# A change to a kernel

A Trainium2 kernel in raw Bass. Each change is traced through the code before it is run; then its result is given, and at the end why.

## The inputs

From the reference program:

~~~python
kernel_name = 'mk_adaln_ffn_d4_seqx_r4_3e25c4'
~~~

The reference program's inputs, by name, type and shape:

~~~text
x: float32 [4, 512, 256]
cond_8: float32 [4, 8]
L0_cond_W_up: float32 [8, 512, 256]
L0_cond_b_up: float32 [8, 512]
L0_cond_W_gate: float32 [8, 512, 256]
L0_cond_b_gate: float32 [8, 512]
L0_cond_W_down: float32 [8, 256, 512]
L0_cond_b_down: float32 [8, 256]
L0_ffn_sim_matrix: float32 [256, 16]
L0_ffn_gates: float32 [16]
L0_ffn_q_proj: float32 [16, 256, 64]
L0_ffn_k_proj: float32 [16, 256, 64]
L0_ffn_v_proj: float32 [16, 256, 64]
L0_ffn_o_proj: float32 [16, 64, 256]
L1_cond_weight: float32 [8, 256, 256]
L1_cond_mask: float32 [256, 256]
L1_cond_bias: float32 [256]
L1_ffn_router_W: float32 [256, 15]
L1_ffn_router_b: float32 [15]
L1_ffn_sW1: float32 [256, 256]
L1_ffn_sb1: float32 [256]
L1_ffn_sW2: float32 [256, 256]
L1_ffn_sb2: float32 [256]
L1_ffn_eW1: float32 [15, 256, 256]
L1_ffn_eb1: float32 [15, 256]
L1_ffn_eW2: float32 [15, 256, 256]
L1_ffn_eb2: float32 [15, 256]
L2_cond_W_base: float32 [256, 256]
L2_cond_b_base: float32 [256]
L2_cond_As: float32 [8, 16, 256]
L2_cond_Bs: float32 [8, 256, 16]
L2_ffn_w_router: float32 [256]
L2_ffn_W1: float32 [256, 1024]
L2_ffn_b1: float32 [1024]
L2_ffn_W2: float32 [1024, 256]
L2_ffn_b2: float32 [256]
L3_cond_skill_gate: float32 [8, 256, 1024]
L3_cond_skill_up: float32 [8, 256, 1024]
L3_cond_skill_down: float32 [8, 1024, 256]
L3_cond_shared_gate: float32 [256, 1024]
L3_cond_shared_up: float32 [256, 1024]
L3_cond_shared_down: float32 [1024, 256]
L3_ffn_gamma1: float32 [256]
L3_ffn_Wq: float32 [256, 256]
L3_ffn_bq: float32 [256]
L3_ffn_Wdown: float32 [256, 64]
L3_ffn_bdown: float32 [64]
L3_ffn_Wup: float32 [64, 512]
L3_ffn_bup: float32 [512]
L3_ffn_Wo: float32 [256, 256]
L3_ffn_bo: float32 [256]
L3_ffn_gamma2: float32 [256]
L3_ffn_Wg: float32 [256, 8]
L3_ffn_bg: float32 [8]
L3_ffn_We: float32 [8, 256, 256]
~~~

## The kernel

This version passes the check below. Parts that the changes do not touch are left out, as marked.

~~~python
from contextlib import ExitStack
import numpy as np
import concourse.bass as bass
from concourse import mybir
ALU = mybir.AluOpType
ACT = mybir.ActivationFunctionType
AX = mybir.AxisListType
F32 = mybir.dt.float32
F32R = mybir.dt.float32r
U32 = mybir.dt.uint32
P = 128
BATCH, T, D = 4, 512, 256
KD = D // P
NT = T // P
# ... lines 15 to 18 left out
QKV = 3 * HD0
# ... lines 20 to 25 left out
HEADS, HD3, L3LAT, E3 = 16, 16, 64, 8
HQ = HEADS // 4
EPS3 = 1e-6
CW, CWE = 1536, 1024
RAW_SLOTS, RAW1_SLOTS, W_SLOTS, W3_SLOTS = 2, 4, 4, 3
PREP_COND, PREP_STEPS = 10, 29
PRIME = 2
# ... lines 33 to 39 left out
CHUNKS = C_L2 + L2_CHUNKS
WIDTHS = ([1024] * 6 + [1536] * 4 + [1024] * 3) * PAIRS + [1024] * TILES1 + [CW2] * L2_CHUNKS
ACT_SPLIT = [C_PAIR * it + c for it in range(PAIRS) for c in range(C_L0C + 2, C_QKV + 2)] + [
    *range(C_L1, CHUNKS)]
Y_LAG = 5
ZERO_SP = 8
TILES3, HID3 = 24, 3
CHUNKS3 = TILES3 // 2
# ... lines 48 to 54 stand in the diff
    c = {6: 0, 9: 1, 14: 2, 17: 3}.get(i)
    return None if b < 2 or c is None else 2 + 4 * (b - 2) + c
class Signal:
    def __init__(self, sem, per_pair, step=1, prime=0):
        self.sem, self.per_pair, self.step, self.prime = sem, per_pair, step, prime
# ... lines 60 to 62 left out
def build(nc, A):
    with ExitStack() as ctx:
        def sb(name, shape, dt=F32):
            return ctx.enter_context(nc.sbuf_tensor(name, shape, dt))
        def sig(name, per_pair, step=1, prime=0):
            return Signal(ctx.enter_context(nc.semaphore(name)), per_pair, step, prime)
# ... lines 69 to 72 left out
        def B(u, i):
            return bank[4 * u + i]
        U = range(2)
        xT = [sb(f"xT{b}", [P, KD, T]) for b in range(BATCH)]
        x_hi = [sb(f"x_hi{u}", [P, KD, T], F32R) for u in U]
        x_lo = [sb(f"x_lo{u}", [P, KD, T], F32R) for u in U]
        h_hi = [sb(f"h_hi{u}", [P, KD, T], F32R) for u in U]
        h_lo = [sb(f"h_lo{u}", [P, KD, T], F32R) for u in U]
        hid_hi = [sb(f"hid_hi{u}", [P, 4, T], F32R) for u in U]
        hid_lo = [sb(f"hid_lo{u}", [P, 4, T], F32R) for u in U]
        F = [sb(f"F{u}", [P, 2, T]) for u in U]
        acc = [sb(f"acc{u}", [P, NT, D]) for u in U]
        G = [sb(f"G{u}", [P, 4 * T]) for u in U]
        base = [sb(f"base{u}", [P, KD, T]) for u in U]
        VW = sb("VW", [P, 2, NT * HEADS * 32])
        raw = [sb(f"raw{i}", [P, CW]) for i in range(RAW_SLOTS)]
        w_hi = [sb(f"w_hi{i}", [P, CW], F32R) for i in range(W3_SLOTS)]
        w_lo = [sb(f"w_lo{i}", [P, CW], F32R) for i in range(W3_SLOTS)]
# ... lines 91 to 95 left out
        K = sb("K", [P, 2176])
        mask1, causal, before = K[:, 0:KD * D], K[:, 512:512 + T], K[:, 1024:1024 + 384 + T]
        b2rows = K[0:E1, 1920:1920 + D]
        raw_s = K[:, 0:CWE]
        ident = sb("ident", [P, P])
        ones = sb("ones", [P, P])
        vecs = sb("vecs", [P, A["vecs"].shape[1]])
        rows = sb("rows", [P, A["rows"].shape[1]])
        NS = A["small"].shape[1]
        small = base[0][:, 0, 0:NS]
        sm_hi = sb("sm_hi", [P, NS], F32R)
        sm_lo = sb("sm_lo", [P, NS], F32R)
        def s2(name, shape, dt=F32):
            return [sb(f"{name}{u}", shape, dt) for u in U]
        lg, pe_, mk, fb, rw = (s2(n, [P, NT, 16]) for n in ("lg", "pexp", "mk", "fb", "rw"))
# ... lines 111 to 113 left out
        st = s2("st", [P, 8, NT])
# ... lines 115 to 131 left out
        V, R, S = A["VEC"], A["ROW"], A["SMALL"]
        def vec(name, m):
            return vecs[:, V[name] + m:V[name] + m + 1]
        def row(name, n):
            return rows[:, R[name]:R[name] + n]
        def small_at(t, name, k, n):
            return t[:, S[name] + k * n:S[name] + (k + 1) * n]
# ... lines 139 to 147 left out
        out_written = sig("out_written", 1, 16)
        l1w_in = sig("l1w_in", 0, 16)
        raw_in = [sig(f"raw_in{i}", 0, 16) for i in range(RAW1_SLOTS)]
        w_hi_ready = sig("w_hi_ready", 0)
        w_hi_act = sig("w_hi_act", 0)
        w_ready = sig("w_ready", 0, prime=PRIME)
# ... lines 154 to 187 left out
        s_in, s_hi, s_ready = (sig("s_in", 0, 16), sig("s_hi", 0), sig("s_ready", 0))
        d3_step = sig("d3_step", TILES3)
        lat_pad = sig("lat_pad", 0)
        base_ready = sig("base_ready", 2)
        ss1, nrm1, rs1, nrm2, rs2 = (sig(n, 1) for n in ("ss1", "nrm1", "rs1", "nrm2", "rs2"))
        rsbc_ready, n3_hi, n3_h = (sig(n, 1) for n in ("rsbc_ready", "n3_hi", "n3_h"))
        n3_F = sig("n3_F", 2)
        q3_ready, q3_sb = (sig(n, 2) for n in ("q3_ready", "q3_sb"))
# ... lines 196 to 201 stand in the diff
        l1_logits, sc_ready = sig_then("l1_logits", 2, "sc_ready", 1)
        l1_exp_in, sc_sb = sig_then("l1_exp_in", 2, "sc_sb", 1)
        l1_exp, sel_ready = sig_then("l1_exp", 2, "sel_ready", 1)
        l1_mask, sig_exp = sig_then("l1_mask", 2, "sig_exp", 1)
# ... lines 206 to 217 left out
        l0_h_hi, kv3_sb = sig_then("l0_h_hi", 4, "kv3_sb", 4)
        l0_sq, sq1 = sig_then("l0_sq", 4, "sq1", 2)
        l0_h, sq2 = sig_then("l0_h", 4, "sq2", 2)
        l0_logits, l3_logits = sig_then("l0_logits", 2, "l3_logits", 1)
        l0_exp_in, l3_exp_in = sig_then("l0_exp_in", 2, "l3_exp_in", 1)
        l0_exp, l3_exp = sig_then("l0_exp", 2, "l3_exp", 1)
        l0_norm, l3_gate = sig_then("l0_norm", 2, "l3_gate", 1)
        l0_rw, base_x = sig_then("l0_rw", 2, "base_x", 1)
        qkv_ready, we_ready = sig_then("qkv_ready", 64, "we_ready", 16)
        qkv_half, we_half = sig_then("qkv_half", 64, "we_half", 16)
        qkv_done, we_done = sig_then("qkv_done", 64, "we_done", 16)
        s0_ready, prod_dve = sig_then("s0_ready", 8, "prod_dve", 16)
        s0_masked, sum_dve = sig_then("s0_masked", 8, "sum_dve", 16)
        s0_max, prod_pool = sig_then("s0_max", 8, "prod_pool", 16)
        s0_p, sum_pool = sig_then("s0_p", 8, "sum_pool", 16)
        mixed, att3_in = sig_then("mixed", 16, "att3_in", 1)
        mixT_ready, o3T_ready = sig_then("mixT_ready", 16, "o3T_ready", 2)
        mix_hi, o3_hi = sig_then("mix_hi", 16, "o3_hi", 2)
        mix_lo, o3_lo = sig_then("mix_lo", 16, "o3_lo", 2)
        s0_pT, att3_exp = sig_then("s0_pT", 8, "att3_exp", 1)
        s0_pT_sb, att3 = sig_then("s0_pT_sb", 8, "att3", 1)
        o0_ready, wo_ready = sig_then("o0_ready", 8, "wo_ready", 2)
        att0, x1_ready = sig_then("att0", 8, "x1_ready", 2)
# ... lines 241 to 258 left out
        prod3 = [quarter3(G[0][:, 1024 * j:1024 * j + 1024]) for j in U]
        prod3_pool = [quarter3(VW[:, 1, 1024 * j:1024 * j + 1024]) for j in U]
        lat_p = [hid_hi[0][:, HID3, :], hid_lo[0][:, HID3, :]]
        l3_hi = hid_hi[1][:].rearrange("p k n -> p (k n)")
        l3_lo = hid_lo[1][:].rearrange("p k n -> p (k n)")
        def special(s):
# ... lines 265 to 273 stand in the diff
        ysb = [F[i % 2][:, i // 2, :] for i in range(4)]
        vrows = VW[:].rearrange("p a (r d) -> p (a r) d", d=D)
        def grow(u, t, j):
            r = TOP1 * t + j
            return vrows[:, r, :] if u == 0 else vrows[:, 12 + r, :] if r < 4 else acc[r // 4 - 1][:, r % 4, :]
        raw1 = [raw[0][:], raw[1][:], VW[:, 0, 0:CW], VW[:, 1, 0:CW]]
        raw1_turns = (TILES1 + RAW1_SLOTS - RAW_SLOTS) // RAW1_SLOTS
        def raw_turn(g):
            if g < C_L1:
                return g // RAW_SLOTS + 1
            return C_L1 // RAW_SLOTS + raw1_turns + (g - C_L1 - TILES1) // RAW_SLOTS + 1
# ... lines 285 to 296 left out
        def tok(t):
            return slice(t * P, (t + 1) * P)
        def mm3(out, sh, sl, mh, ml, first, last, begin=False):
            i = nc.tensor.matmul(out, sh, mh, start=first, stop=False)
            if begin:
                i.then_inc(w_begun.sem, 1)
            nc.tensor.matmul(out, sh, ml, start=False, stop=False)
# ... lines 304 to 309 stand in the diff
            hs, shape = slice(HQ * quarter, HQ * quarter + HQ), [P, HQ, 16, 16]
            if phase == "scores":
                a = q3[w][:, t, hs, :].unsqueeze(2).broadcast_to(shape)
                b = kv3[:, t, 0:D].rearrange("p (g d) -> p g d", d=HD3).unsqueeze(1).broadcast_to(shape)
# ... lines 314 to 319 left out
        def _(sp):
# ... lines 321 to 381 left out
            def dense(n, b):
                if n % CHUNKS3 == 0:
                    for j in U:
                        top3[j] = sp.value_load(cidx[0:1, b:b + 1, j:j + 1], min_val=0, max_val=COND - 1)
                j, c = EXPERTS3[n % CHUNKS3 // 4], n % 4
                sp.wait_ge(*w_ready(0, CHUNKS + n + 1 - RAW_SLOTS))
# ... lines 388 to 398 stand in the diff
            load_special(0)
            dense(2, 0)
            for b in range(BATCH + 2):
                for i in range(TILES3):
                    n = CHUNKS3 * b + (i + 5) // 2
                    if i % 2 == 1 and n < CHUNKS3 * BATCH:
                        dense(n, n // CHUNKS3)
# ... lines 406 to 415 stand in the diff
            pool.sem_inc(w_ready.sem, PRIME)
            pool.tensor_copy(sm_hi[:], small).then_inc(prep_pool.sem, 1)
            pool.wait_ge(prep_pool.sem, 1)
            pool.tensor_tensor(sm_lo[:], small, sm_hi[:].bitcast(F32), ALU.subtract).then_inc(prep_pool.sem, 1)
            hi_made = [0]
            def split(g):
                s, n = g % W_SLOTS, A["widths"][g]
                if g in ACT_SPLIT:
                    pool.wait_ge(*w_hi_act(0, ACT_SPLIT.index(g) + 1))
                    pool.wait_ge(*w_ready(0, g))
# ... lines 426 to 467 left out
            def dense_lo(n):
                pool.wait_ge(*d3_hi(0, n + 1))
                pool.sem_inc(passed.sem, 1)
                nc.gpsimd.tensor_tensor(w_lo[n % W3_SLOTS][:], raw[n % 2][:], w_hi[n % W3_SLOTS][:].bitcast(F32),
                                        ALU.subtract).then_inc(w_ready.sem, 1)
# ... lines 473 to 479 stand in the diff
                                        ALU.subtract).then_inc(x3_lo.sem, 1)
            def half_sweep(q, h):
                phase, t, k = half3(h)
                if phase == "scores":
                    pool.wait_ge(*q3_sb(q, t // 2 + 1))
                    pool.wait_ge(*kv3_sb(q, t + 1))
                else:
                    pool.wait_ge(*att3(q, 1))
                if h >= 2:
                    pool.wait_ge(*sum_pool(q, h - 1))
                elif q >= 1:
                    pool.wait_ge(*sum_pool(q - 1, 15 + h))
                product3(nc.gpsimd, prod3_pool[h % 2], 2 + k, q % 2, phase, t).then_inc(prod_pool.sem, 1)
            x_lo3(0)
# ... lines 494 to 500 stand in the diff
                    if i % 2 == 0 and 2 <= n < CHUNKS3 * BATCH:
                        dense_lo(n)
                    for h in range(16):
                        if HALF_SLOT[h] == i and 0 <= q < BATCH:
                            half_sweep(q, h)
                        if HALF_SLOT[h] == i + TILES3 and 0 <= p < BATCH:
                            half_sweep(p, h)
                    if special_at(b, i) is not None:
                        special_lo(special_at(b, i))
                    if i == 6 and 1 <= b < BATCH - 1:
                        x_lo3(b + 1)
                    if i == 15 and p >= 0:
                        pool.wait_ge(*g2_h(p, 2))
# ... lines 514 to 519 stand in the diff
            pe.sem_inc(w_begun.sem, PRIME)
            pe.wait_ge(prep.sem, PREP_COND + 1)
            for k in range(KD):
                mm = nc.tensor.matmul(bank[0][:, 0:E0], ones[:], simn[:, k, :], start=k == 0, stop=k == KD - 1)
            mm.then_inc(prep_pe.sem, 1)
            pe.wait_ge(prep.sem, PREP_STEPS)
            def weights(g):
                pe.wait_ge(*w_ready(0, g + 1))
                return w_hi[g % W_SLOTS], w_lo[g % W_SLOTS]
            for it in range(PAIRS):
                g0 = C_PAIR * it
                for cc in range(2):
                    for u in U:
                        if cc == 0:
                            pe.wait_ge(*x_pair(it, u + 1))
                        wh, wl = weights(g0 + C_L0C + 2 * cc + u)
# ... lines 536 to 545 left out
                for u in U:
                    wh, wl = weights(g0 + C_L0C + 4 + u)
# ... lines 548 to 565 left out
                for g in range(8):
                    wh, wl = weights(g0 + C_QKV + g // 2)
# ... lines 568 to 829 left out
            def l3_up(b, i):
                g, ml = TILES3 * b + i, i % 2
                n = g // 2
                pe.wait_ge(*w_ready(0, CHUNKS + n + 1))
                if i == 0:
                    pe.wait_ge(*x3_lo(b, 1))
                wh, wl = w_hi[n % W3_SLOTS], w_lo[n % W3_SLOTS]
                for kind, ready, free in ((0, g3_ready, g3_gelu), (1, u3_ready, g3_hid)):
                    if g >= 2:
                        pe.wait_ge(*free(0, g - 1))
                    else:
                        pe.wait_ge(*wbc_sb(2 + ml, 1))
                    for k in range(KD):
                        cols = slice(512 * kind + D * k + P * ml, 512 * kind + D * k + P * ml + P)
                        mm = mm3(PB[ml][kind][:], wh[:, cols], wl[:, cols], x_hi[b % 2][:, k, :], x_lo[b % 2][:, k, :],
                                 k == 0, k == KD - 1)
                    mm.then_inc(ready.sem, 1)
            def l3_down(g):
                b, i, ml, n = g // TILES3, g % TILES3, g % 2, g // 2
                wh, wl = w_hi[n % W3_SLOTS], w_lo[n % W3_SLOTS]
                pe.wait_ge(*g3_hid(0, g + 1))
                if i == 0 and b < 2:
                    pe.wait_ge(*x2_done(2 + b, 1))
                elif i == 0 and b == 2:
                    pe.wait_ge(*kv3_sb(0, 4))
                elif i == 0:
                    pe.wait_ge(*x_final(b - 3, 2))
                for m in range(KD):
                    cols = slice(1024 + D * ml + P * m, 1024 + D * ml + P * m + P)
                    mm = mm3(B(b % 2, 2 + m)[:], wh[:, cols], wl[:, cols], hid_hi[0][:, g % HID3, :],
                             hid_lo[0][:, g % HID3, :], i == 0, i == TILES3 - 1)
                mm.then_inc(d3_step.sem, 1)
# ... lines 862 to 867 left out
            def queries(w, tp, dst):
                for t in (2 * tp, 2 * tp + 1):
                    for k in range(KD):
                        cols = slice(D * k, D * k + D)
                        mm = mm3(dst[:, D * (t % 2):D * (t % 2) + D], h_hi[w][:, k, tok(t)], h_lo[w][:, k, tok(t)],
                                 l3_hi[:, cols], l3_lo[:, cols], k == 0, k == KD - 1)
                mm.then_inc(q3_ready.sem, 1)
            def keys_values(t, dst):
                cols = slice(640, 640 + 2 * D)
                mm3(dst[:], lat_p[0][:, tok(t)], lat_p[1][:, tok(t)], l3_hi[:, cols], l3_lo[:, cols],
                    True, True).then_inc(kv3_ready.sem, 1)
# ... lines 879 to 915 left out
            def finish3(p, i, x, y):
# ... lines 917 to 953 left out
            def experts3(p, j, dst):
                w, c, t = p % 2, j // 4, j % 4
                _, wh, wl = special(2 + c)
                if t == 0:
                    pe.wait_ge(*s_ready(0, 2 + 4 * p + c + 1))
                if j == 0 and p < BATCH - 1:
                    pe.wait_ge(*kv3_sb(p + 1, 4))
                elif j == 1:
                    pe.wait_ge(*l3_exp_in(p, 1))
                elif j >= 2:
                    pe.wait_ge(*we_done(p, j - 1))
                for k in range(KD):
                    cols = slice(512 * k, 512 * k + 512)
# ... lines 967 to 985 stand in the diff
                              (before, "before"), (mask1, "mask1")):
                act.dma_start(dst, A[name]).then_inc(const_in.sem, 16)
            act.wait_ge(const_in.sem, 16 * 9)
            act.wait_ge(prep.sem, PREP_COND)
            nc.scalar.activation(cexp[:], cexp[:], ACT.Exp).then_inc(prep_act.sem, 1)
            nc.scalar.activation(sg[:], row("gates", E0), ACT.Exp, scale=-1.0).then_inc(prep_act.sem, 1)
            act.wait_ge(prep_pe.sem, 1)
            nc.scalar.activation(cs, bank[0][:, 0:E0], ACT.Sqrt).then_inc(prep_act.sem, 1)
            for b in range(BATCH):
                act.dma_start(xT[b][:], A["x"][b]).then_inc(x_in[b].sem, 16)
            nc.scalar.activation(zeros, mask1, ACT.Copy, scale=0.0).then_inc(zeros_made.sem, 1)
# ... lines 997 to 1132 left out
            for b in range(BATCH):
                u = b % 2
                for m in range(8):
# ... lines 1136 to 1159 left out
                    if m == 5:
                        act.wait_ge(*sel_ready(b, 1))
                        nc.scalar.activation(st[u][:, 6, :], st[u][:, 3, :], ACT.Exp,
                                             scale=-1.0).then_inc(sig_exp.sem, 1)
                act.wait_ge(*wbc_ready(b, 1))
                nc.scalar.activation(G[u][:, T:2 * T], B(u, 0)[:], ACT.Copy).then_inc(wbc_sb.sem, 1)
            def dense_hi(n):
                act.wait_ge(*raw_in[n % 2](0, raw_turn(CHUNKS + n)))
                if n < W3_SLOTS:
                    act.wait_ge(*f2_down(BATCH - 1, 2 * n + 2))
                else:
                    act.wait_ge(*d3_step(0, 2 * (n + 1 - W3_SLOTS)))
                nc.scalar.activation(w_hi[n % W3_SLOTS][:], raw[n % 2][:], ACT.Copy).then_inc(d3_hi.sem, 1)
# ... lines 1173 to 1186 stand in the diff
                act.wait_ge(*kv3_ready(q, t + 1))
                nc.scalar.activation(kv3[:, t, :], src[:], ACT.Copy).then_inc(kv3_sb.sem, 1)
            def attention3_before(q, i, x, y):
                w = q % 2
                if i == 2:
                    act.wait_ge(*d3_step(q, TILES3))
                    if q >= 2:
                        act.wait_ge(*out_written(0, q - 1))
                    for m in range(KD):
                        nc.scalar.activation(F[w][:, m, :], (x, y)[m][:], ACT.Square).then_inc(sq1.sem, 1)
# ... lines 1197 to 1212 left out
            def attention3_after(q, i):
                w = q % 2
                if i == 4:
                    act.wait_ge(*n3_F(q, 2))
                    nc.scalar.activation(h_hi[w][:], F[w][:], ACT.Copy).then_inc(n3_hi.sem, 1)
                if i == 19:
                    act.wait_ge(*att3_in(q, 1))
                    nc.scalar.activation(att3_p[w], att3_p[w], ACT.Exp,
                                         scale=float(HD3) ** -0.5).then_inc(att3_exp.sem, 1)
            def finish3_before(p, i, x, y):
                w = p % 2
                if i == 5:
                    for m in range(KD):
                        act.wait_ge(*o3T_ready(p, m + 1))
                        nc.scalar.activation(h_hi[w][:, m, :], (x, y)[m][:], ACT.Copy).then_inc(o3_hi.sem, 1)
                if i == 11:
                    act.wait_ge(*l3_logits(p, 1))
                    root(st[w][:, 1, :], y[:, 0:NT]).then_inc(nrm2.sem, 1)
            def finish3_after(p, i):
                w = p % 2
                if i == 7:
                    act.wait_ge(*x1_ready(p, 2))
                    for m in range(KD):
                        nc.scalar.activation(h_hi[w][:, m, :], base[w][:, m, :], ACT.Identity,
                                             scale=vec("gamma2", m)).then_inc(g2_hi.sem, 1)
                    for m in range(KD):
                        nc.scalar.activation(F[w][:, m, :], base[w][:, m, :], ACT.Square).then_inc(sq2.sem, 1)
# ... lines 1240 to 1246 stand in the diff
                    g, n = TILES3 * b + i, CHUNKS3 * b + i // 2 + 1
                    if 0 <= q < BATCH:
                        attention3_before(q, i, x, y)
                    if 0 <= p < BATCH:
                        finish3_before(p, i, x, y)
# ... lines 1252 to 1254 left out
                    if b < BATCH:
# ... lines 1256 to 1262 left out
                        if g >= HID3:
                            act.wait_ge(*d3_step(0, g + 1 - HID3))
                        elif g == 0:
                            act.wait_ge(*f2_down(BATCH - 2, 8))
                        nc.scalar.activation(hid_hi[0][:, g % HID3, :], PB[g % 2][1][:], ACT.Copy).then_inc(g3_hi.sem, 1)
                    if next_chunk and b > 0:
                        dense_hi(n)
                    if 0 <= q < BATCH:
                        attention3_after(q, i)
                    if 0 <= p < BATCH:
                        finish3_after(p, i)
                    if special_at(b, i) is not None:
# ... lines 1275 to 1280 stand in the diff
            done = [0]
            def prepare(ins):
                done[0] += 1
                ins.then_inc(prep.sem, 1)
                dve.wait_ge(prep.sem, done[0])
# ... lines 1286 to 1313 left out
            at = slice(S["sim"], S["sim"] + KD * E0)
# ... lines 1315 to 1319 left out
            for it in range(PAIRS):
# ... lines 1321 to 1591 left out
                for u in U:
                    dve.wait_ge(*sh_out(it, u + 1))
                    for m in range(KD):
                        ins = v.tensor_tensor(xT[2 * it + u][:, m, :], xT[2 * it + u][:, m, :], B(u, m)[:], ALU.add)
# ... lines 1596 to 1647 left out
            def add_experts(b):
                dve.wait_ge(*accT_ready(b, 1))
                for m in range(KD):
                    ins = v.tensor_tensor(xT[b][:, m, :], xT[b][:, m, :], B(b % 2, 2 + m)[:], ALU.add)
# ... lines 1652 to 1696 left out
            def add_ffn(b):
# ... lines 1698 to 1701 left out
                for m in range(KD):
                    step(v.scalar_tensor_tensor(F[u][:, m, :], B(u, 2 + m)[:], vec("b2", m), G[u][:, T:2 * T],
                                                ALU.add, ALU.mult))
                    ins = v.tensor_tensor(xT[b][:, m, :], xT[b][:, m, :], F[u][:, m, :], ALU.add)
# ... lines 1706 to 1748 left out
            def step3(ins):
                steps3[0] += 1
                ins.then_inc(dve3_step.sem, 1)
                dve.wait_ge(dve3_step.sem, steps3[0])
# ... lines 1753 to 1768 left out
            def product(q, h):
                phase, t, k = half3(h)
                if phase == "scores":
                    dve.wait_ge(*q3_sb(q, t // 2 + 1))
                    dve.wait_ge(*kv3_sb(q, t + 1))
                elif h == 8:
                    dve.wait_ge(*att3(q, 1))
                if h >= 2:
                    dve.wait_ge(*sum_dve(q, h - 1))
                elif q >= 1:
                    dve.wait_ge(*sum_dve(q - 1, 15 + h))
                product3(v, prod3[h % 2], k, q % 2, phase, t).then_inc(prod_dve.sem, 1)
# ... lines 1781 to 1784 left out
            def sum_own(q, h):
                dve.wait_ge(*prod_dve(q, h + 1))
                sum3(q, h, prod3[h % 2], h % 2).then_inc(sum_dve.sem, 1)
            def sum_of_pool(q, h):
                dve.wait_ge(*prod_pool(q, h + 1))
                sum3(q, h, prod3_pool[h % 2], 2 + h % 2).then_inc(sum_pool.sem, 1)
            def heads3(col):
                return col.unsqueeze(3).broadcast_to([P, NT, HEADS, HEADS])
            def softmax3_in(q):
                w = q % 2
                dve.wait_ge(*sum_dve(q, 8))
                dve.wait_ge(*sum_pool(q, 8))
                step3(v.tensor_reduce(lg[w][:], att3_p[w], AX.X, ALU.max))
                v.tensor_tensor(att3_p[w], att3_p[w], heads3(lg[w][:]), ALU.subtract).then_inc(att3_in.sem, 1)
            def softmax3(q):
                w = q % 2
                dve.wait_ge(*att3_exp(q, 1))
                step3(v.tensor_reduce(pe_[w][:], att3_p[w], AX.X, ALU.add))
                step3(v.reciprocal(mk[w][:], pe_[w][:]))
                v.tensor_tensor(att3_p[w], att3_p[w], heads3(mk[w][:]), ALU.mult).then_inc(att3.sem, 1)
# ... lines 1805 to 1842 left out
                step3(v.tensor_tensor(lgu, lgu, row("bg", E3).unsqueeze(1).broadcast_to([P, NT, E3]), ALU.add))
# ... lines 1844 to 1856 left out
            def finish3_first(p, i, x, y):
# ... lines 1858 to 1868 left out
                        v.scalar_tensor_tensor(base[w][:, m, :], (x, y)[m][:], vec("bo", m), base[w][:, m, :],
                                               ALU.add, ALU.add).then_inc(x1_ready.sem, 1)
# ... lines 1871 to 1883 left out
            def finish3_second(p, i, x, y):
                w = p % 2
                if i == 8:
                    for m in range(KD):
                        dve.wait_ge(*g2_hi(p, m + 1))
                        v.scalar_tensor_tensor(h_lo[w][:, m, :], base[w][:, m, :], vec("gamma2", m),
                                               h_hi[w][:, m, :].bitcast(F32), ALU.mult,
                                               ALU.subtract).then_inc(g2_h.sem, 1)
                for j in range(16):
                    if max(WE_SLOT[j], 12) == i:
                        experts3(p, j, (x, y)[j % 2])
            def experts3(p, j, src):
                w, c, t = p % 2, j // 4, j % 4
                out = acc[w][:, t, :]
                dve.wait_ge(*we_ready(p, j + 1))
                if c == 0:
                    v.tensor_scalar(out, src[:, 0:D], rw[w][:, t, 0:1], None, ALU.mult).then_inc(we_half.sem, 1)
                else:
                    dve.wait_ge(*we_done(p, j - 3))
                    v.scalar_tensor_tensor(out, src[:, 0:D], rw[w][:, t, 2 * c:2 * c + 1], out, ALU.mult,
                                           ALU.add).then_inc(we_half.sem, 1)
# ... lines 1905 to 1911 stand in the diff
                    if b < BATCH:
                        gated(b, i)
                    if 0 <= p < BATCH:
                        finish3_first(p, i, x, y)
# ... lines 1916 to 1924 left out
                    for h in range(16):
                        r = q if HALF_SLOT[h] == i else p if HALF_SLOT[h] == i + TILES3 else -1
                        if 0 <= r < BATCH:
                            sum_own(r, h)
                            if h % 8 > 0:
                                sum_of_pool(r, h - 1)
                    if 0 <= q < BATCH:
# ... lines 1932 to 1937 stand in the diff
        return w.reshape(-1, P, w.shape[-1]).transpose(1, 0, 2)
    def side(*parts):
        return np.concatenate([p.reshape(p.shape[0], -1) for p in parts], axis=1)
    def percol(v):
# ... lines 1942 to 2005 left out
        at = np.cumsum([0] + [p.shape[1] for _, p in parts]).tolist()
# ... lines 2007 to 2017 left out
    A = {n: nc.dram_tensor(f"in_{n}", a.shape, F32, kind="ExternalInput").ap() for n, a in arrays.items()}
    A["out"] = nc.dram_tensor("out_x", (BATCH, P, KD, T), F32, kind="ExternalOutput").ap()
    for n, m in (("xs", ROWS1), ("ys", TILES1 * SLOTS1)):
        A[n] = nc.dram_tensor(n, (m, D), F32, kind="Internal").ap()
# ... lines 2022 to 2028 left out
~~~

## The check

Each version is built for the chip and then run in the instruction-level simulator with its race detector on. The run must end, and the outputs must be finite and agree with the reference within bounds. A version can fail by a data race, a semaphore race, a deadlock, NaN or inf, wrong values, a read of memory that it has not written, or a refusal by the build. The simulator fills memory that was never written with NaN and refuses most reads of bytes that still belong to an earlier tile. The race detector takes semaphore waits and drains, with what follows from them, as order. Queue order serves between TensorE's matmuls and transposes, except in the row-tile case below; on another engine it does not order a compute instruction's write after an earlier compute instruction's read, whatever the distance. It also counts as data races, when nothing orders them, two engines on one PSUM bank and 32-partition quadrant, reads included; two matmuls from different row tiles of one tiling mode into one bank and quadrant; and two Pool instructions in which different Q7 cores both read or both write the same 16 partitions, the cores being counted from each operand's start partition. A wait on an engine's compute instruction covers its earlier compute instructions. Most reads of SBUF or PSUM bytes last written under another tensor's name are refused, padding included.

## Change 1, to the kernel above

~~~diff
--- before.py
+++ after.py
@@ -48,7 +48,7 @@
 EXPERTS3 = (2, 0, 1)
 HALF_SLOT = [*range(10, 18), *range(20, 28)]
 WE_SLOT = [11, 12, 12, 13, 13, 14, 14, 15, 16, 16, 17, 18, 18, 19, 20, 20]
-SPECIALS = 2 + 4 * BATCH
+SPECIALS = 2 + 4 * (BATCH - 1)
 def special_at(b, i):
     if b == 0:
         return {4: 0, 9: 1}.get(i)
@@ -196,6 +196,7 @@
         lat_ready, lat_hi, lat_lo = (sig(n, 1) for n in ("lat_ready", "lat_hi", "lat_lo"))
         g2_hi, g2_h = (sig(n, 2) for n in ("g2_hi", "g2_h"))
         acc3T_ready, x_final = (sig("acc3T_ready", 2), sig("x_final", 2))
+        we_summed = sig("we_summed", 0)
         l1c_ready, l2c_ready = sig_then("l1c_ready", 4, "l2c_ready", 2)
         l1c_hi, l2c_hi = sig_then("l1c_hi", 4, "l2c_hi", 2)
         l1c_h, l2c_h = sig_then("l1c_h", 4, "l2c_h", 2)
@@ -265,9 +266,19 @@
             if s < 2:
                 at = slice(0, 640) if s == 0 else slice(640, 640 + 1024)
                 return (640, 1024)[s], l3_hi[:, at], l3_lo[:, at]
+            if s >= SPECIALS - 2:
+                i = s - (SPECIALS - 2)
+                return CWE, w_hi[i][:, 0:CWE], w_lo[i][:, 0:CWE]
             if s % 2 == 0:
                 return CWE, w_last[:, 0:CWE], w_last[:, CWE:2 * CWE]
             return CWE, we_hi[:], w_last[:, 2 * CWE:3 * CWE]
+        raw_special = [SPECIALS - 3, SPECIALS - 2]
+        def special_in(s):
+            n = special(s)[0]
+            if s in raw_special:
+                i = raw_special.index(s)
+                return raw[i][:, 0:n], raw_in[i](0, raw_turn(CHUNKS + CHUNKS3 * BATCH - 2 + i) + 1)
+            return raw_s[:, 0:n], s_in(0, s + 1 - sum(r < s for r in raw_special))
         hrow = [G[u][:, 0:NT * D].rearrange("p (t d) -> p t d", t=NT) for u in U]
         earlier = base[1][:, 1, 384:512]
         xt = [base[i % 2][:, i // 2, :].rearrange("p (s d) -> p s d", s=2) for i in range(4)]
@@ -304,6 +315,16 @@
             return nc.tensor.matmul(out, sl, mh, start=False, stop=last)
         PB = [(B(0, 0), B(0, 1)), (B(1, 0), B(1, 1))]
         gelu3 = [G[1][:, 512 * i:512 * i + T] for i in U]
+        LQ, LP = BATCH - 1, BATCH - 2
+        WQ = LQ % 2
+        mlp_x, mlp_y, att_x, att_y = B(1, 2), B(1, 3), B(0, 2), B(0, 3)
+        sum_bank = [B(0, 0), B(0, 1)]
+        scaled = [G[1][:, 512 * i:512 * i + 2 * D] for i in U]
+        out_bank = [B(1, 0), B(1, 1)]
+        we_bank = [mlp_y, att_x, att_y, mlp_x]
+        halves = [slice(0, 2 * P), slice(2 * P, 4 * P)]
+        def of_half(a):
+            return a.rearrange("p (m n) -> p m n", m=KD)
         def half3(h):
             return ("scores", "values")[h // 8], h % 8 // 2, h % 2
         def product3(eng, dst, quarter, w, phase, t):
@@ -388,11 +409,15 @@
                 sp.dma_start(raw[n % 2][:], A["shared"][c] if j == 2 else A["skill"][bass.ds(top3[j], 1), c]
                              ).then_inc(raw_in[n % 2].sem, 16)
             def load_special(s):
-                if s > 0:
+                if s in raw_special:
+                    sp.wait_ge(*w_ready(0, CHUNKS + CHUNKS3 * BATCH - 1 + raw_special.index(s)))
+                elif s == SPECIALS - 1:
+                    sp.wait_ge(*s_ready(0, s - 2))
+                elif s > 0:
                     sp.wait_ge(*s_ready(0, s))
-                n = special(s)[0]
-                sp.dma_start(raw_s[:, 0:n], A["l3q"] if s == 0 else A["l3ko"] if s == 1 else A["l3e"][(s - 2) % 4]
-                             ).then_inc(s_in.sem, 16)
+                at, done = special_in(s)
+                sp.dma_start(at, A["l3q"] if s == 0 else A["l3ko"] if s == 1 else A["l3e"][(s - 2) % 4]
+                             ).then_inc(done[0], 16)
             top3 = [None, None]
             dense(0, 0)
             dense(1, 0)
@@ -406,10 +431,13 @@
                     s = special_at(b, i)
                     if s is not None and s + 1 < SPECIALS:
                         load_special(s + 1)
-                    if b >= 2 and i == TILES3 - 1:
+                    if 2 <= b < BATCH + 1 and i == TILES3 - 1:
                         sp.wait_ge(*x_final(b - 2, 2))
                         sp.dma_start(A["out"][b - 2], base[b % 2][:]).then_inc(out_written.sem, 16)
-            sp.wait_ge(*out_written(0, BATCH))
+            for c in U:
+                sp.wait_ge(*x_final(LQ, c + 1))
+                sp.dma_start(A["out"][LQ][:, :, halves[c]], base[WQ][:, :, halves[c]]).then_inc(out_written.sem, 16)
+            sp.wait_ge(*out_written(0, BATCH + 1))
         @block.gpsimd
         def _(pool):
             pool.wait_ge(const_in.sem, 16 * 9)
@@ -473,7 +501,7 @@
             def special_lo(s):
                 n, hi, lo = special(s)
                 pool.wait_ge(*s_hi(0, s + 1))
-                nc.gpsimd.tensor_tensor(lo, raw_s[:, 0:n], hi.bitcast(F32), ALU.subtract).then_inc(s_ready.sem, 1)
+                nc.gpsimd.tensor_tensor(lo, special_in(s)[0], hi.bitcast(F32), ALU.subtract).then_inc(s_ready.sem, 1)
             def x_lo3(b):
                 pool.wait_ge(*x3_hi(b, 1))
                 nc.gpsimd.tensor_tensor(x_lo[b % 2][:], xT[b][:], x_hi[b % 2][:].bitcast(F32),
@@ -494,7 +522,7 @@
             dense_lo(0)
             x_lo3(1)
             dense_lo(1)
-            for b in range(BATCH + 2):
+            for b in range(BATCH):
                 q, p = b - 1, b - 2
                 for i in range(TILES3):
                     n = CHUNKS3 * b + i // 2 + 1
@@ -514,6 +542,26 @@
                         pool.wait_ge(*sq2(p, 2))
                         nc.gpsimd.tensor_tensor(base[p % 2][:], base[p % 2][:], xT[p][:],
                                                 ALU.add).then_inc(base_x.sem, 1)
+            for h in range(12, 16):
+                half_sweep(LP, h)
+            special_lo(10)
+            special_lo(11)
+            special_lo(12)
+            for h in range(2):
+                half_sweep(LQ, h)
+            special_lo(13)
+            for h in range(2, 8):
+                half_sweep(LQ, h)
+            pool.wait_ge(*g2_h(LP, 2))
+            pool.wait_ge(*sq2(LP, 2))
+            nc.gpsimd.tensor_tensor(base[LP % 2][:], base[LP % 2][:], xT[LP][:], ALU.add).then_inc(base_x.sem, 1)
+            for h in range(8, 16):
+                half_sweep(LQ, h)
+            for c in U:
+                pool.wait_ge(*g2_h(LQ, 2 * c + 2))
+                pool.wait_ge(*sq2(LQ, c + 1))
+                nc.gpsimd.tensor_tensor(base[WQ][:, :, halves[c]], base[WQ][:, :, halves[c]], xT[LQ][:, :, halves[c]],
+                                        ALU.add).then_inc(base_x.sem, 1)
         @block.tensor
         def _(pe):
             pe.wait_ge(const_in.sem, 16 * 9)
@@ -967,19 +1015,130 @@
                     mm = mm3(dst[:], h_hi[w][:, k, tok(t)], h_lo[w][:, k, tok(t)], wh[:, cols], wl[:, cols],
                              k == 0, k == KD - 1)
                 mm.then_inc(we_ready.sem, 1)
-            for b in range(BATCH + 2):
+            for b in range(BATCH):
                 q, p = b - 1, b - 2
                 x, y = B((b - 1) % 2, 2), B((b - 1) % 2, 3)
                 for i in range(TILES3):
                     g = TILES3 * b + i
-                    if b < BATCH:
-                        l3_up(b, i)
-                    if 2 <= g < TILES3 * BATCH + 2:
+                    l3_up(b, i)
+                    if g >= 2:
                         l3_down(g - 2)
-                    if 0 <= q < BATCH:
+                    if 0 <= q:
                         attention3(q, i, x, y)
-                    if 0 <= p < BATCH:
+                    if 0 <= p:
                         finish3(p, i, x, y)
+            def last_experts(p, n, c, t, dst):
+                _, wh, wl = special(2 + 4 * LP + c)
+                pe.wait_ge(*s_ready(0, 2 + 4 * LP + c + 1))
+                for k in range(KD):
+                    cols = slice(512 * k, 512 * k + 512)
+                    mm = mm3(dst[:], h_hi[p % 2][:, k, tok(t)], h_lo[p % 2][:, k, tok(t)], wh[:, cols], wl[:, cols],
+                             k == 0, k == KD - 1)
+                mm.then_inc(we_ready.sem, 1)
+            def experts_lp(*js):
+                for j in js:
+                    pe.wait_ge(*(we_done(LP, j - 3) if j >= 4 else kv3_sb(LQ, 4)))
+                    last_experts(LP, j, j % 4, j // 4, we_bank[j % 4])
+                    if j >= 2:
+                        sum_lp(j - 2)
+            def sum_lp(j):
+                t, c = j // 4, j % 4
+                pe.wait_ge(*we_done(LP, j + 1))
+                for e in U:
+                    for m in range(KD):
+                        mm = nc.tensor.matmul(sum_bank[m][:, tok(t)], scaled[j % 2][:, D * e + P * m:D * e + P * m + P],
+                                              ident[:], start=c == 0 and e == 0, stop=c == 3 and e == 1)
+                        if j == 15 and e == 1:
+                            mm.then_inc(acc3T_ready.sem, 1)
+                if j < 15:
+                    mm.then_inc(we_summed.sem, 1)
+            def experts_lq(c, *js):
+                for j in js:
+                    n = 8 * c + j
+                    pe.wait_ge(*(we_done(LQ, n - 3) if n >= 4 else x_final(LP, 2) if n >= 2 else we_done(LP, 16)))
+                    last_experts(LQ, n, j // 2, 2 * c + j % 2, we_bank[(n + 2) % 4])
+            def heads_half(c):
+                pe.wait_ge(*l3_exp_in(LP, 1))
+                pe.wait_ge(*sum_dve(LQ, 12 + 4 * c))
+                pe.wait_ge(*sum_pool(LQ, 12 + 4 * c))
+                for m in range(KD):
+                    for j in U:
+                        mm = nc.tensor.transpose(out_bank[c][:, 2 * P * m + P * j:2 * P * m + P * j + P],
+                                                 acc[WQ][:, 2 * c + j, P * m:P * m + P], ident[:])
+                mm.then_inc(o3T_ready.sem, 1)
+            def wo_half(c):
+                pe.wait_ge(*o3_lo(LQ, c + 1))
+                for m in range(KD):
+                    for k in range(KD):
+                        cols = slice(1152 + D * k + P * m, 1152 + D * k + P * m + P)
+                        mm = mm3(out_bank[c][:, 2 * P * m:2 * P * m + 2 * P], l3_hi[:, cols], l3_lo[:, cols],
+                                 h_hi[WQ][:, k, halves[c]], h_lo[WQ][:, k, halves[c]], k == 0, k == KD - 1)
+                mm.then_inc(wo_ready.sem, 1)
+            def gate_half(c):
+                pe.wait_ge(*sq2(LQ, c + 1))
+                pe.wait_ge(*x1_ready(LQ, 2 * c + 2))
+                for j in U:
+                    for k in range(KD):
+                        nc.tensor.matmul(out_bank[c][:, j:j + 1], F[LP % 2][:, k, tok(2 * c + j)], ones[:, 0:1],
+                                         start=k == 0, stop=k == KD - 1)
+                pe.wait_ge(*g2_h(LQ, 2 * c + 2))
+                for j in U:
+                    for k in range(KD):
+                        at = tok(2 * c + j)
+                        mm = mm3(out_bank[c][:, 64 + E3 * j:64 + E3 * j + E3], h_hi[WQ][:, k, at], h_lo[WQ][:, k, at],
+                                 small_at(sm_hi, "wg", k, E3), small_at(sm_lo, "wg", k, E3), k == 0, k == KD - 1)
+                mm.then_inc(l3_logits.sem, 1)
+            def sums_transposed(c):
+                pe.wait_ge(*we_done(LQ, 8 * c + 8))
+                pe.wait_ge(*l3_exp_in(LQ, c + 1))
+                for m in range(KD):
+                    for j in U:
+                        mm = nc.tensor.transpose(out_bank[c][:, 2 * P * m + P * j:2 * P * m + P * j + P],
+                                                 acc[WQ][:, 2 * c + j, P * m:P * m + P], ident[:])
+                mm.then_inc(acc3T_ready.sem, 1)
+            l3_down(TILES3 * BATCH - 2)
+            l3_down(TILES3 * BATCH - 1)
+            attention3(LQ, 2, att_x, att_y)
+            attention3(LQ, 3, att_x, att_y)
+            pe.wait_ge(*n3_h(LQ, 1))
+            for k in range(KD):
+                cols = slice(512 + L3LAT * k, 512 + L3LAT * k + L3LAT)
+                mm = mm3(att_x[0:L3LAT, :], l3_hi[:, cols], l3_lo[:, cols], h_hi[WQ][:, k, :], h_lo[WQ][:, k, :],
+                         k == 0, k == KD - 1)
+            mm.then_inc(lat_ready.sem, 1)
+            queries(WQ, 0, att_y)
+            queries(WQ, 1, mlp_x)
+            pe.wait_ge(*lat_lo(LQ, 1))
+            keys_values(0, mlp_y)
+            keys_values(1, att_x)
+            pe.wait_ge(*q3_sb(LQ, 1))
+            keys_values(2, att_y)
+            pe.wait_ge(*q3_sb(LQ, 2))
+            keys_values(3, mlp_x)
+            pe.wait_ge(*sum_dve(LP, 16))
+            pe.wait_ge(*sum_pool(LP, 16))
+            for m in range(KD):
+                for t in range(NT):
+                    mm = nc.tensor.transpose(out_bank[m][:, tok(t)], acc[LP % 2][:, t, P * m:P * m + P], ident[:])
+                mm.then_inc(o3T_ready.sem, 1)
+            finish3(LP, 6, *out_bank)
+            finish3(LP, 10, *out_bank)
+            experts_lp(*range(13))
+            heads_half(0)
+            wo_half(0)
+            experts_lp(13, 14, 15)
+            sum_lp(14)
+            sum_lp(15)
+            gate_half(0)
+            experts_lq(0, 0, 1, 2, 3)
+            heads_half(1)
+            wo_half(1)
+            experts_lq(0, 4, 5, 6, 7)
+            gate_half(1)
+            experts_lq(1, 0, 1, 2, 3)
+            sums_transposed(0)
+            experts_lq(1, 4, 5, 6, 7)
+            sums_transposed(1)
         @block.scalar
         def _(act):
             for dst, name in ((small, "small"), (cond_er[:], "cond_er"), (b2rows, "b2rows"), (causal, "causal"),
@@ -1173,14 +1332,16 @@
             def special_hi(s):
                 n, hi, _ = special(s)
                 p, c = (s - 2) // 4, (s - 2) % 4
-                act.wait_ge(*s_in(0, s + 1))
+                act.wait_ge(*special_in(s)[1])
                 if s < 4:
                     act.wait_ge(*f2_down(BATCH - 1, 8))
+                elif s >= SPECIALS - 2:
+                    act.wait_ge(*d3_step(0, TILES3 * BATCH))
                 elif c < 2:
                     act.wait_ge(*we_ready(p - 1, 4 * c + 12))
                 else:
                     act.wait_ge(*we_ready(p, 4 * c - 4))
-                nc.scalar.activation(hi, raw_s[:, 0:n], ACT.Copy).then_inc(s_hi.sem, 1)
+                nc.scalar.activation(hi, special_in(s)[0], ACT.Copy).then_inc(s_hi.sem, 1)
             def root(dst, src):
                 return nc.scalar.activation(dst, src, ACT.Sqrt, scale=1.0 / D, bias=vec("eps", 0))
             def keys_values_out(q, t, src):
@@ -1240,7 +1401,7 @@
                 if i == 11:
                     act.wait_ge(*l3_exp_in(p, 1))
                     nc.scalar.activation(pe_[w][:, :, 0:E3], lg[w][:, :, 0:E3], ACT.Exp).then_inc(l3_exp.sem, 1)
-            for b in range(BATCH + 2):
+            for b in range(BATCH):
                 q, p = b - 1, b - 2
                 x, y = B((b - 1) % 2, 2), B((b - 1) % 2, 3)
                 for i in range(TILES3):
@@ -1275,6 +1436,63 @@
                         special_hi(special_at(b, i))
                     if i == 5 and 1 <= b < BATCH - 1:
                         nc.scalar.activation(x_hi[(b + 1) % 2][:], xT[b + 1][:], ACT.Copy).then_inc(x3_hi.sem, 1)
+            def scale_lp(*js):
+                for j in js:
+                    t, c = j // 4, j % 4
+                    act.wait_ge(*we_ready(LP, j + 1))
+                    act.wait_ge(*l3_gate(LP, 1))
+                    if j >= 2:
+                        act.wait_ge(*we_summed(0, j - 1))
+                    for e, done in ((0, we_half), (1, we_done)):
+                        nc.scalar.activation(scaled[j % 2][:, D * e:D * e + D], we_bank[j % 4][:, D * e:D * e + D], ACT.Copy,
+                                             scale=rw[LP % 2][:, t, 2 * c + e:2 * c + e + 1]).then_inc(done.sem, 1)
+            def heads_rounded(c):
+                act.wait_ge(*o3T_ready(LQ, c + 1))
+                nc.scalar.activation(h_hi[WQ][:, :, halves[c]], of_half(out_bank[c][:]), ACT.Copy).then_inc(o3_hi.sem, 1)
+            def norm_rounded(c):
+                act.wait_ge(*x1_ready(LQ, 2 * c + 2))
+                for m in range(KD):
+                    nc.scalar.activation(h_hi[WQ][:, m, halves[c]], base[WQ][:, m, halves[c]], ACT.Identity,
+                                         scale=vec("gamma2", m)).then_inc(g2_hi.sem, 1)
+                nc.scalar.activation(F[LP % 2][:, :, halves[c]], base[WQ][:, :, halves[c]], ACT.Square
+                                     ).then_inc(sq2.sem, 1)
+            def gate_roots(c):
+                act.wait_ge(*l3_logits(LQ, c + 1))
+                root(st[WQ][:, 1, 2 * c:2 * c + 2], out_bank[c][:, 0:2]).then_inc(nrm2.sem, 1)
+            def gate_exps(c):
+                act.wait_ge(*l3_exp_in(LQ, c + 1))
+                nc.scalar.activation(pe_[WQ][:, 2 * c:2 * c + 2, 0:E3], lg[WQ][:, 2 * c:2 * c + 2, 0:E3],
+                                     ACT.Exp).then_inc(l3_exp.sem, 1)
+            attention3_before(LQ, 2, mlp_x, mlp_y)
+            attention3_before(LQ, 3, att_x, att_y)
+            special_hi(10)
+            attention3_after(LQ, 4)
+            special_hi(11)
+            special_hi(12)
+            attention3_before(LQ, 8, att_x, att_y)
+            act.wait_ge(*prod_dve(LP, 16))
+            act.wait_ge(*prod_pool(LP, 16))
+            keys_values_out(LQ, 0, mlp_y)
+            keys_values_out(LQ, 1, att_x)
+            keys_values_out(LQ, 2, att_y)
+            keys_values_out(LQ, 3, mlp_x)
+            finish3_before(LP, 5, *out_bank)
+            finish3_after(LP, 7)
+            special_hi(13)
+            finish3_before(LP, 11, *out_bank)
+            finish3_after(LP, 11)
+            scale_lp(*range(5))
+            attention3_after(LQ, 19)
+            scale_lp(*range(5, 13))
+            heads_rounded(0)
+            scale_lp(13, 14, 15)
+            norm_rounded(0)
+            gate_roots(0)
+            gate_exps(0)
+            heads_rounded(1)
+            norm_rounded(1)
+            gate_roots(1)
+            gate_exps(1)
         @block.vector
         def _(dve):
             v = nc.vector
@@ -1905,7 +2123,7 @@
                 dve.wait_ge(*we_half(p, j + 1))
                 v.scalar_tensor_tensor(out, src[:, D:2 * D], rw[w][:, t, 2 * c + 1:2 * c + 2], out, ALU.mult,
                                        ALU.add).then_inc(we_done.sem, 1)
-            for b in range(BATCH + 2):
+            for b in range(BATCH):
                 q, p = b - 1, b - 2
                 x, y = B((b - 1) % 2, 2), B((b - 1) % 2, 3)
                 for i in range(TILES3):
@@ -1932,6 +2150,135 @@
                         attention3_second(q, i)
                     if 0 <= p < BATCH:
                         finish3_second(p, i, x, y)
+            def sweep(q, h):
+                product(q, h)
+                sum_own(q, h)
+            def experts_lq(c, *js):
+                for j in js:
+                    n, e, t = 8 * c + j, j // 2, 2 * c + j % 2
+                    src, out = we_bank[(n + 2) % 4], acc[WQ][:, t, :]
+                    dve.wait_ge(*we_ready(LQ, n + 1))
+                    if e == 0:
+                        v.tensor_scalar(out, src[:, 0:D], rw[WQ][:, t, 0:1], None, ALU.mult).then_inc(we_half.sem, 1)
+                    else:
+                        dve.wait_ge(*we_done(LQ, n - 1))
+                        v.scalar_tensor_tensor(out, src[:, 0:D], rw[WQ][:, t, 2 * e:2 * e + 1], out, ALU.mult,
+                                               ALU.add).then_inc(we_half.sem, 1)
+                    dve.wait_ge(*we_half(LQ, n + 1))
+                    v.scalar_tensor_tensor(out, src[:, D:2 * D], rw[WQ][:, t, 2 * e + 1:2 * e + 2], out, ALU.mult,
+                                           ALU.add).then_inc(we_done.sem, 1)
+            def heads_residue(c):
+                dve.wait_ge(*o3_hi(LQ, c + 1))
+                v.tensor_tensor(h_lo[WQ][:, :, halves[c]], of_half(out_bank[c][:]), h_hi[WQ][:, :, halves[c]].bitcast(F32),
+                                ALU.subtract).then_inc(o3_lo.sem, 1)
+            def x1_half(c):
+                dve.wait_ge(*wo_ready(LQ, c + 1))
+                for m in range(KD):
+                    v.scalar_tensor_tensor(base[WQ][:, m, halves[c]], out_bank[c][:, 2 * P * m:2 * P * m + 2 * P],
+                                           vec("bo", m), base[WQ][:, m, halves[c]], ALU.add,
+                                           ALU.add).then_inc(x1_ready.sem, 1)
+            def norm_residue(c):
+                for m in range(KD):
+                    dve.wait_ge(*g2_hi(LQ, 2 * c + m + 1))
+                    v.scalar_tensor_tensor(h_lo[WQ][:, m, halves[c]], base[WQ][:, m, halves[c]], vec("gamma2", m),
+                                           h_hi[WQ][:, m, halves[c]].bitcast(F32), ALU.mult,
+                                           ALU.subtract).then_inc(g2_h.sem, 1)
+            def gate_in_half(c):
+                at, n = slice(2 * c, 2 * c + 2), [P, 2, E3]
+                lgu = lg[WQ][:, at, 0:E3]
+                dve.wait_ge(*nrm2(LQ, c + 1))
+                step3(v.reciprocal(st[WQ][:, 2, at], st[WQ][:, 1, at]))
+                step3(v.tensor_tensor(lgu, out_bank[c][:, 64:64 + 2 * E3].rearrange("p (t e) -> p t e", t=2),
+                                      st[WQ][:, 2, at].unsqueeze(2).broadcast_to(n), ALU.mult))
+                step3(v.tensor_tensor(lgu, lgu, row("bg", E3).unsqueeze(1).broadcast_to(n), ALU.add))
+                step3(v.tensor_reduce(st[WQ][:, 0, at], lgu, AX.X, ALU.max))
+                v.tensor_tensor(lgu, lgu, st[WQ][:, 0, at].unsqueeze(2).broadcast_to(n),
+                                ALU.subtract).then_inc(l3_exp_in.sem, 1)
+            def gate_half(c):
+                at = slice(2 * c, 2 * c + 2)
+                pu = pe_[WQ][:, at, 0:E3]
+                dve.wait_ge(*l3_exp(LQ, c + 1))
+                step3(v.tensor_reduce(st[WQ][:, 3, at], pu, AX.X, ALU.add))
+                step3(v.reciprocal(st[WQ][:, 4, at], st[WQ][:, 3, at]))
+                step3(v.tensor_tensor(st[WQ][:, 4, at], st[WQ][:, 4, at], st[WQ][:, 2, at], ALU.mult))
+                v.tensor_tensor(rw[WQ][:, at, 0:E3], pu, st[WQ][:, 4, at].unsqueeze(2).broadcast_to([P, 2, E3]),
+                                ALU.mult).then_inc(l3_gate.sem, 1)
+                dve.wait_ge(*l3_gate(LQ, c + 1))
+            def final_half(c):
+                dve.wait_ge(*base_x(LQ, c + 1))
+                dve.wait_ge(*acc3T_ready(LQ, c + 1))
+                v.tensor_tensor(base[WQ][:, :, halves[c]], base[WQ][:, :, halves[c]], of_half(out_bank[c][:]),
+                                ALU.add).then_inc(x_final.sem, 1)
+            sweep(LP, 12)
+            sum_of_pool(LP, 11)
+            sweep(LP, 13)
+            attention3_first(LQ, 3, att_x, att_y)
+            sum_of_pool(LP, 12)
+            sweep(LP, 14)
+            attention3_first(LQ, 4, att_x, att_y)
+            sum_of_pool(LP, 13)
+            product(LP, 15)
+            attention3_first(LQ, 5, att_x, att_y)
+            sum_own(LP, 15)
+            sum_of_pool(LP, 14)
+            sum_of_pool(LP, 15)
+            attention3_first(LQ, 8, att_x, att_y)
+            attention3_first(LQ, 9, mlp_x, mlp_y)
+            sweep(LQ, 0)
+            finish3_first(LP, 6, *out_bank)
+            sweep(LQ, 1)
+            sum_of_pool(LQ, 0)
+            finish3_first(LP, 7, *out_bank)
+            sweep(LQ, 2)
+            sum_of_pool(LQ, 1)
+            finish3_second(LP, 8, *out_bank)
+            sweep(LQ, 3)
+            sum_of_pool(LQ, 2)
+            sweep(LQ, 4)
+            sum_of_pool(LQ, 3)
+            finish3_first(LP, 11, *out_bank)
+            sweep(LQ, 5)
+            sum_of_pool(LQ, 4)
+            finish3_first(LP, 12, *out_bank)
+            sweep(LQ, 6)
+            sum_of_pool(LQ, 5)
+            sweep(LQ, 7)
+            sum_of_pool(LQ, 6)
+            sum_of_pool(LQ, 7)
+            softmax3_in(LQ)
+            softmax3(LQ)
+            sweep(LQ, 8)
+            for h in range(9, 12):
+                sweep(LQ, h)
+                sum_of_pool(LQ, h - 1)
+            sum_of_pool(LQ, 11)
+            sweep(LQ, 12)
+            heads_residue(0)
+            sweep(LQ, 13)
+            sum_of_pool(LQ, 12)
+            x1_half(0)
+            sweep(LQ, 14)
+            sum_of_pool(LQ, 13)
+            norm_residue(0)
+            sweep(LQ, 15)
+            sum_of_pool(LQ, 14)
+            finish3_first(LP, 23, *sum_bank)
+            sum_of_pool(LQ, 15)
+            gate_in_half(0)
+            gate_half(0)
+            experts_lq(0, 0, 1)
+            heads_residue(1)
+            experts_lq(0, 2, 3)
+            x1_half(1)
+            experts_lq(0, 4, 5)
+            norm_residue(1)
+            experts_lq(0, 6, 7)
+            gate_in_half(1)
+            gate_half(1)
+            experts_lq(1, 0, 1, 2, 3)
+            final_half(0)
+            experts_lq(1, 4, 5, 6, 7)
+            final_half(1)
 def layouts(i):
     f = {}
     def cols(w):
~~~

### Trace

1. Hunks in order.
 - `SPECIALS` goes from 18 to 14. `we_summed` is a new semaphore.
 - `special(12)` and `special(13)` use `w_hi[0..1]`/`w_lo[0..1]`. `special_in` puts loads 11 and 12 in `raw[0]` and `raw[1]`, the rest in `raw_s`.
 - New names: `LQ=3`, `LP=2`, `WQ=1`. `mlp_*` is B(1,2..3), `att_*` is B(0,2..3), `sum_bank` is B(0,0..1), `out_bank` is B(1,0..1). `scaled` lies in `G[1]`.
 - SP: new load guards and a final store in two halves.
 - Pool, PE, ACT and DVE: main loops stop at `BATCH`, followed by hand-ordered tails. ACT scales the LP experts, and PE sums them in PSUM against `ident`.

2. Special numbering. `special_at(4, i)` still gives 10..13 at i=6, 9, 14, 17, so SP loads 11, 12 and 13 at b=4, and 10 at b=3, i=17. Batch 3 needs no new loads: `last_experts` takes `special(2 + 4 * LP + c)`, and the source is `A["l3e"][(s - 2) % 4]`, the same four blocks.

3. Load guards and counts.
 - `s_in`: load 10 waits for count 11. Load 13 has 13+1-2 = 12, matching twelve increments (0..10 and 13).
 - Load 11 into `raw[0]` waits for `w_ready` CHUNKS+47, so chunk 46, the last in `raw[0]`, is split. Load 12 waits for CHUNKS+48, chunk 47 in `raw[1]`.
 - The turn is `raw_turn(CHUNKS+46+i)+1`, the next one.
 - Load 13 reuses `raw_s` after `s_ready(0, 11)`, which is special 10 finished. These close.

4. Do specials 12 and 13 overwrite live dense weights? `special_hi` waits for `d3_step(0, TILES3 * BATCH)` = 96, all down matmuls, so slots 0 and 1 are dead. Pool writes `w_lo` only after `s_hi`. Special 10 waits for `we_ready(1, 12)` and 11 for `we_ready(1, 16)`, the last readers of those `w_last`/`we_hi` parts. Closed.

5. Attention of batch 3 in new banks. Is `att_x` (B(0,2)) free of batch 1's final DVE read? `attention3_before(LQ, 2)` waits for `out_written(0, 2)`; store 1 waited for `x_final(1, 2)`. PE uses the bank after ACT's results, whose waits are in left-out lines of `attention3`. `keys_values(1, att_x)` follows `lat_lo(LQ, 1)`. `keys_values(2, att_y)` and `(3, mlp_x)` follow `q3_sb` 1 and 2. `kv3` is single: ACT waits for `prod_dve(LP, 16)` and `prod_pool(LP, 16)` before `keys_values_out`. Closed as far as printed.

6. LP/LQ sweeps. In b=3 the main loop covers h=0..11 of LP (slots 10..17 and 20..23), with pool sums up to 10. The tail does own sums 12..15 and pool sums 11..15. Pool h=12 needs `sum_pool(LP, 11)`, pool sums 0..10: already made. h=13 needs pool sum 11, h=14 sum 12, h=15 sum 13; each stands in the DVE tail before anything that needs Pool's later product. For LQ, pool h=0 and 1 wait for `sum_pool(LP, 15)` and 16. Pool sum 7 precedes `softmax3_in`.

7. LP experts.
 - `we_bank[j % 4]` for j=0..3 waits for `kv3_sb(LQ, 4)`, which empties all four banks; j=4 waits for `we_done(LP, 1)`, and j=15 for 12.
 - `scaled[j % 2]`: at j=2 ACT waits for `we_summed` 1 (sum 0), at j=15 for 14 (sum 13).
 - PE at j=4 runs `sum_lp(2)`, which waits for `we_done(LP, 3)`; ACT made that before its j=4. No cycle.
 - `scaled` lies over `gelu3`, whose readers are behind `g3_hid` 96, waited in `l3_down(95)`.

8. Do the accumulation groups in `sum_bank` damage each other? `start=c == 0 and e == 0`, t=j//4: t=0 takes j=0..3, closes, then t=1 starts in the same bank. The Trainium skill's PSUM page says a start flag clears the bits of the whole 2 KiB bank in the written quadrants, not the data. Only one group per bank is open, so t=0's finished data stays. In `wo_half` and `gate_half` each column group also ends before the next starts. Values: stationary `scaled[token, d]` against `ident` gives [d, token], the layout of `base`.

9. Operands: `activation(..., ACT.Copy, scale=rw[...])` takes a [P, 1] scale. The ScalarE page allows pointer scales; the older lines use Identity for that. No listed rule forbids Copy, so a small doubt about the builder remains. The matmul with `ident` is fp32 on both sides, out to PSUM.

10. Semaphores raised by two engines. `we_half`/`we_done` come from ACT for LP and DVE otherwise. DVE's first LQ increment follows `we_ready(LQ, 1)`, which PE issues after `we_done(LP, 16)`, so all ACT increments are before it. The switch from DVE (batch 1) to ACT rests on PE's batch 1 transposes, in left-out lines.

11. Half counts for LQ. `x1_ready` gets two per half, waits 8 and 10. `g2_hi`/`g2_h`: 2c+m+1 and 2c+2. `sq2`, `o3_*`, `wo_ready`: one per half. `base_x(3, 1)`=4 and `(3, 2)`=5 with LP's third before. `l3_logits`, `nrm2`, `l3_exp`, `l3_gate` likewise run one over, harmless in the last batch. `acc3T_ready`: LP two, LQ two. `out_written`: five stores, wait 80, the full total.

12. LQ buffers. `heads_half(0)` reads `acc[1][:, 0:2]` after `sum_dve` and `sum_pool` 12; h=8..11 are tokens t=0 and 1. `out_bank[0]` is free by `l3_exp_in(LP, 1)`. `wo_half` overwrites after `o3_lo`, `gate_half` after `x1_ready`, `sums_transposed` after `l3_exp_in`. `F[0]` is rewritten after `x1_ready(LQ, 2)`, behind PE's `finish3(LP, 10)`. DVE's first write to `acc[1]` tokens 0 and 1 follows `heads_half(0)` through `we_ready`; tokens 2 and 3 follow `heads_half(1)`. Updates of one t wait for `we_done(LQ, n - 1)`, item n-2, the same t. Pool's add to `base` halves follows `g2_h` and `sq2`, so no reader is left.

13. Deadlock walk.
 - ACT `special_hi(13)` needs load 13, which needs `special_lo(10)` on Pool after h=15 of LP: available.
 - `experts_lp` j=3 needs `special_lo(13)`, after pool h=0 and 1 of LQ, which need only `kv3_sb(LQ, 1)` and `q3_sb`.
 - `attention3_after(LQ, 19)` stands after five scales; these need `l3_gate(LP)`, which `finish3_first(LP, 12)` should give before `softmax3_in`.
 - ACT `scale_lp(12)` needs sum 10, made at PE j=12. ACT `heads_rounded(0)` precedes scales 13..15, as PE has `wo_half(0)` before experts 13.
 - DVE `norm_residue(0)` waits for ACT after scale 15; PE reaches sum 13 without DVE. `finish3_first(LP, 23)` precedes `gate_in_half(0)`, and PE n=2 waits for `x_final(LP, 2)`: available.
 - PE n=7 needs `we_done(LQ, 4)`, made by DVE before `x1_half(1)`. `final_half(0)` follows n=11, and `sums_transposed(0)` needs only `we_done` 8 and `l3_exp_in`. No cycle.

14. Weighing. No fault appears. The riskiest access is the reuse of `we_bank` and `scaled` between PE and ACT, closed by `we_done(LP, j - 3)` and `we_summed(0, j - 1)`. What remains is left-out behaviour of the stage helpers called with new banks. The forecast is a pass.

Verdict before the run: it passes the check (chance of passing: 82 in 100).

### Result

The version passed the check. It also gave the right result on a Trainium2 chip.

## Why change 1 passed

A near version failed with a semaphore race:

~~~text
SemaphoreRace: Activation (I-12618) waits for semaphore $189 s_in >= 192, which can be met by SP (I-1937) (incremented it to 192) and also by SP (I-1939) (incremented it to 208): on hardware the wait may pass after either.
~~~

From that version to this one (the hunks that bear on the fault; 4 others are left out):

~~~diff
--- before.py
+++ after.py
@@ -274,6 +274,10 @@
             return CWE, we_hi[:], w_last[:, 2 * CWE:3 * CWE]
         raw_special = [SPECIALS - 3, SPECIALS - 2]
-        def special_raw(s):
-            return raw[raw_special.index(s)] if s in raw_special else raw_s
+        def special_in(s):
+            n = special(s)[0]
+            if s in raw_special:
+                i = raw_special.index(s)
+                return raw[i][:, 0:n], raw_in[i](0, raw_turn(CHUNKS + CHUNKS3 * BATCH - 2 + i) + 1)
+            return raw_s[:, 0:n], s_in(0, s + 1 - sum(r < s for r in raw_special))
         hrow = [G[u][:, 0:NT * D].rearrange("p (t d) -> p t d", t=NT) for u in U]
         earlier = base[1][:, 1, 384:512]
@@ -406,15 +410,13 @@
                              ).then_inc(raw_in[n % 2].sem, 16)
             def load_special(s):
-                n, to = special(s)[0], raw_s
                 if s in raw_special:
-                    g = CHUNKS + CHUNKS3 * BATCH - 2 + raw_special.index(s)
-                    sp.wait_ge(*w_ready(0, g + 1))
-                    to = raw[g % 2]
+                    sp.wait_ge(*w_ready(0, CHUNKS + CHUNKS3 * BATCH - 1 + raw_special.index(s)))
                 elif s == SPECIALS - 1:
                     sp.wait_ge(*s_ready(0, s - 2))
                 elif s > 0:
                     sp.wait_ge(*s_ready(0, s))
-                sp.dma_start(to[:, 0:n], A["l3q"] if s == 0 else A["l3ko"] if s == 1 else A["l3e"][(s - 2) % 4]
-                             ).then_inc(s_in.sem, 16)
+                at, done = special_in(s)
+                sp.dma_start(at, A["l3q"] if s == 0 else A["l3ko"] if s == 1 else A["l3e"][(s - 2) % 4]
+                             ).then_inc(done[0], 16)
             top3 = [None, None]
             dense(0, 0)
@@ -1330,5 +1333,5 @@
                 n, hi, _ = special(s)
                 p, c = (s - 2) // 4, (s - 2) % 4
-                act.wait_ge(*s_in(0, s + 1))
+                act.wait_ge(*special_in(s)[1])
                 if s < 4:
                     act.wait_ge(*f2_down(BATCH - 1, 8))
~~~

The easiest place to break is the pair of loads into `raw[0]` and `raw[1]`. Load 12 waits only for `w_ready` at `CHUNKS + 48`, not for load 11, so both DMAs can be in flight.

In the near version both raised `s_in`. ACT's wait for special 11 was `s_in(0, 12)`, which is 192. SP I-1937 raised the semaphore to 192 (likely load 11) and I-1939 to 208 (likely load 12). The message gives the rule: a wait that either increment can meet is a race. The DMA page gives the chip side: engines finish independently, so a later DMA's early increments can fill an earlier one's count.

Here `return raw[i][:, 0:n], raw_in[i](0, raw_turn(CHUNKS + CHUNKS3 * BATCH - 2 + i) + 1)` gives each load its slot's own semaphore. The previous increment on it, for chunk 46 or 47, was already consumed: the load waits for that chunk's `w_ready`, which follows ACT's `dense_hi`.

`s_in` keeps loads 0 to 10 and 13. Load 13 waits for `s_ready(0, 11)`, hence for special 10 and its `s_in` wait of 11; it alone supplies count 12. The near version's run stopped at this race. What it would do on a chip is not run.

The trace in hindsight. Step 3 decided it, though only by counts: it gave the guards and turns correctly (11, 12, `CHUNKS + 47`, `CHUNKS + 48`) but never asked whether loads 11 and 12 could be in flight on one semaphore, and step 14 ranked `we_bank` and `scaled` as riskiest. Step 13 is false in "PE reaches sum 13 without DVE": `wo_half(0)` waits for `o3_lo(LQ, 1)`, raised by `heads_residue(0)`. It stands earlier on DVE than `norm_residue(0)`, so there is still no cycle. Step 13 is also false in that Pool's h=0 and 1 of LQ need "only" `kv3_sb(LQ, 1)` and `q3_sb`: `half_sweep` also waits there for `sum_pool(LP, 15)` and `sum_pool(LP, 16)`, as step 6 says. DVE makes those sums before `sweep(LQ, 0)`, so this adds no cycle either. Steps 5, 10 and part of 13 rested on left-out helper lines. The result settles step 9's doubt about `ACT.Copy` with a `[P, 1]` scale, and the doubt about the helpers called with new banks.

To carry over. When a change sends loads to extra buffers so that two DMAs can be in flight, check for each wait that every increment on its semaphore that it does not count is ordered after the wait or after the increments that it counts, as a semaphore for each load gives here, besides checking the counts.
